# Attention's probability-times-value product moved from fp32 to split 16-bit operands, with finer PSUM hand-over

A Trainium2 kernel in raw Bass, reviewed for correctness before it was run.

## The reference

~~~python
import numpy as np
import jax
import jax.numpy as jnp
def _softmax(x, axis=-1):
    return jax.nn.softmax(x, axis=axis)
def _gelu(x):
    return jax.nn.gelu(x, approximate=True)
def _silu(x):
    return jax.nn.silu(x)
def _sigmoid(x):
    return jax.nn.sigmoid(x)
def _layernorm(x, axis=-1, eps=1e-05):
    m = jnp.mean(x, axis=axis, keepdims=True)
    v = jnp.var(x, axis=axis, keepdims=True)
    return (x - m) / jnp.sqrt(v + eps)
def _scatter_add(tgt, idx, src, axis=0):
    return tgt.at[idx].add(src)
def _segment_sum(src, seg, n):
    return jax.ops.segment_sum(src, seg, n)
kernel_name = 'mk_xattn_ffn_d1_seqx_r4_939086'
def setup_inputs(seed: int=0):
    np.random.seed(seed)
    _w = jnp.asarray
    def _rec_inputs():
        import jax
        import jax.numpy as jnp
        _rk = jax.random.key(seed)
        x = -0.0002928 + 1 * jax.random.normal(jax.random.fold_in(_rk, 1), (16, 128, 256), jnp.float32)
        _lenS = 128 - jax.random.randint(jax.random.fold_in(_rk, 7), (16,), 0, max(1, 128 // 4) + 1, jnp.int32)
        _lenS2 = 128 - jax.random.randint(jax.random.fold_in(_rk, 8), (16,), 0, max(1, 128 // 4) + 1, jnp.int32)
        _ctx_1024P = jax.random.normal(jax.random.fold_in(_rk, 11), (16, 16, 256), jnp.float32)
        _ctx_1024c = jax.random.dirichlet(jax.random.fold_in(_rk, 511), 0.3 * jnp.ones((16,), jnp.float32), (16, 128))
        _ctx_1024t = jnp.einsum('bsk,bkd->bsd', _ctx_1024c, _ctx_1024P)
        _ctx_1024t = _ctx_1024t * jax.lax.rsqrt(jnp.mean(jnp.square(_ctx_1024t)) + 1e-12) * 0.953939
        ctx_1024 = -1.39393e-06 + 0.999914 * (_ctx_1024t + 0.3 * jax.random.normal(jax.random.fold_in(_rk, 611), (16, 128, 256), jnp.float32))
        return (x, ctx_1024)
    x, ctx_1024 = _rec_inputs()
    def _L0_xattn_setup():
        import jax, jax.numpy as jnp
        import numpy as np
        D_MODEL = 256
        N_HEAD = 16
        D_HEAD = D_MODEL // N_HEAD
        key = jax.random.key(seed)
        ks = jax.random.split(key, 6)
        B, L, M = (2, 512, 512)
        q = jax.random.normal(ks[0], (B, L, D_MODEL), dtype=jnp.float32)
        kv = jax.random.normal(ks[1], (B, L, D_MODEL), dtype=jnp.float32)
        mem = jax.random.normal(ks[2], (B, M, D_MODEL), dtype=jnp.float32)
        s = 1.0 / np.sqrt(D_MODEL)
        w_q = jax.random.normal(ks[3], (D_MODEL, D_MODEL), dtype=jnp.float32) * s
        w_kv = jax.random.normal(ks[4], (D_MODEL, 2 * D_HEAD), dtype=jnp.float32) * s
        w_concat = jax.random.normal(ks[5], (D_MODEL, D_MODEL), dtype=jnp.float32) * s
        return {'q': q, 'kv': kv, 'mem': mem, 'w_q': w_q, 'w_kv': w_kv, 'w_concat': w_concat}
    _L0_xattn_all = _L0_xattn_setup()
    _L0_xattn_in = {k: v for k, v in _L0_xattn_all.items() if k in ('w_q', 'w_kv', 'w_concat')}
    del _L0_xattn_all
    def _L0_ffn_setup():
        import math
        import jax, jax.numpy as jnp
        import numpy as np
        HIDDEN = 256
        INTER = 1024
        EXPERTS = 8
        B, T = (4, 512)
        EPS = 1e-12
        CAP_FACTOR = 1.0
        MIN_CAP = 4
        def layer_norm(x, g, b, eps=EPS):
            m = jnp.mean(x, axis=-1, keepdims=True)
            v = jnp.var(x, axis=-1, keepdims=True)
            return (x - m) * jax.lax.rsqrt(v + eps) * g + b
        def top1_gate(x, wg, capacity):
            logits = x @ wg
            gates = jax.nn.softmax(logits, axis=-1)
            E = wg.shape[-1]
            idx = jnp.argmax(gates, axis=-1)
            mask1 = jax.nn.one_hot(idx, E, dtype=gates.dtype)
            locations = jnp.cumsum(mask1, axis=0) - mask1
            mask1 = mask1 * (locations < capacity).astype(gates.dtype)
            gates1_s = jnp.sum(gates * mask1, axis=-1)
            loc_s = jnp.sum(locations * mask1, axis=-1).astype(jnp.int32)
            loc_oh = jax.nn.one_hot(loc_s, capacity, dtype=gates.dtype)
            combine = gates1_s[:, None, None] * mask1[:, :, None] * loc_oh[:, None, :]
            dispatch = jax.lax.stop_gradient((combine > 0).astype(x.dtype))
            return (combine, dispatch)
        key = jax.random.key(seed)
        ks = jax.random.split(key, 8)
        s = 0.02
        return {'x': jax.random.normal(ks[0], (B, T, HIDDEN), jnp.float32), 'attn_nw': jnp.ones((HIDDEN,), jnp.float32), 'attn_nb': jnp.zeros((HIDDEN,), jnp.float32), 'wg': jax.random.normal(ks[1], (HIDDEN, EXPERTS), jnp.float32) * s, 'inter_w': jax.random.normal(ks[2], (EXPERTS, HIDDEN, INTER), jnp.float32) * s, 'inter_b': jnp.zeros((EXPERTS, INTER), jnp.float32), 'output_w': jax.random.normal(ks[3], (EXPERTS, INTER, HIDDEN), jnp.float32) * s, 'output_b': jnp.zeros((EXPERTS, HIDDEN), jnp.float32), 'res_inter_w': jax.random.normal(ks[4], (HIDDEN, INTER), jnp.float32) * s, 'res_inter_b': jnp.zeros((INTER,), jnp.float32), 'res_output_w': jax.random.normal(ks[5], (INTER, HIDDEN), jnp.float32) * s, 'res_output_b': jnp.zeros((HIDDEN,), jnp.float32), 'res_coef': jax.random.normal(ks[6], (HIDDEN, 2), jnp.float32) * s}
    _L0_ffn_all = _L0_ffn_setup()
    _L0_ffn_in = {k: v for k, v in _L0_ffn_all.items() if k in ('attn_nw', 'attn_nb', 'wg', 'inter_w', 'inter_b', 'output_w', 'output_b', 'res_inter_w', 'res_inter_b', 'res_output_w', 'res_output_b', 'res_coef')}
    del _L0_ffn_all
    return {'x': x, 'ctx_1024': ctx_1024, 'L0_xattn_w_q': _L0_xattn_in['w_q'], 'L0_xattn_w_kv': _L0_xattn_in['w_kv'], 'L0_xattn_w_concat': _L0_xattn_in['w_concat'], 'L0_ffn_attn_nw': _L0_ffn_in['attn_nw'], 'L0_ffn_attn_nb': _L0_ffn_in['attn_nb'], 'L0_ffn_wg': _L0_ffn_in['wg'], 'L0_ffn_inter_w': _L0_ffn_in['inter_w'], 'L0_ffn_inter_b': _L0_ffn_in['inter_b'], 'L0_ffn_output_w': _L0_ffn_in['output_w'], 'L0_ffn_output_b': _L0_ffn_in['output_b'], 'L0_ffn_res_inter_w': _L0_ffn_in['res_inter_w'], 'L0_ffn_res_inter_b': _L0_ffn_in['res_inter_b'], 'L0_ffn_res_output_w': _L0_ffn_in['res_output_w'], 'L0_ffn_res_output_b': _L0_ffn_in['res_output_b'], 'L0_ffn_res_coef': _L0_ffn_in['res_coef']}
def reference(x, ctx_1024, L0_xattn_w_q, L0_xattn_w_kv, L0_xattn_w_concat, L0_ffn_attn_nw, L0_ffn_attn_nb, L0_ffn_wg, L0_ffn_inter_w, L0_ffn_inter_b, L0_ffn_output_w, L0_ffn_output_b, L0_ffn_res_inter_w, L0_ffn_res_inter_b, L0_ffn_res_output_w, L0_ffn_res_output_b, L0_ffn_res_coef):
    import jax
    import jax.numpy as jnp
    def _L0_xattn_ref(q, kv, mem, w_q, w_kv, w_concat):
        import jax, jax.numpy as jnp
        import numpy as np
        D_MODEL = 256
        N_HEAD = 16
        D_HEAD = D_MODEL // N_HEAD
        B, L, D = q.shape
        c = jnp.concatenate([mem, kv], axis=1)
        qh = (q @ w_q).reshape(B, L, N_HEAD, D_HEAD).transpose(0, 2, 1, 3)
        kvp = c @ w_kv
        k, v = (kvp[..., :D_HEAD], kvp[..., D_HEAD:])
        attn_score = jnp.einsum('bhid,bjd->bhij', qh, k) / np.sqrt(D_HEAD)
        attn_prob = jax.nn.softmax(attn_score, axis=-1)
        out = jnp.einsum('bhij,bjd->bhid', attn_prob, v)
        out = out.transpose(0, 2, 1, 3).reshape(B, L, D)
        return out @ w_concat
    def _L0_ffn_ref(x, attn_nw, attn_nb, wg, inter_w, inter_b, output_w, output_b, res_inter_w, res_inter_b, res_output_w, res_output_b, res_coef):
        import math
        import jax, jax.numpy as jnp
        import numpy as np
        HIDDEN = 256
        INTER = 1024
        EXPERTS = 8
        B, T = (4, 512)
        EPS = 1e-12
        CAP_FACTOR = 1.0
        MIN_CAP = 4
        def layer_norm(x, g, b, eps=EPS):
            m = jnp.mean(x, axis=-1, keepdims=True)
            v = jnp.var(x, axis=-1, keepdims=True)
            return (x - m) * jax.lax.rsqrt(v + eps) * g + b
        def top1_gate(x, wg, capacity):
            logits = x @ wg
            gates = jax.nn.softmax(logits, axis=-1)
            E = wg.shape[-1]
            idx = jnp.argmax(gates, axis=-1)
            mask1 = jax.nn.one_hot(idx, E, dtype=gates.dtype)
            locations = jnp.cumsum(mask1, axis=0) - mask1
            mask1 = mask1 * (locations < capacity).astype(gates.dtype)
            gates1_s = jnp.sum(gates * mask1, axis=-1)
            loc_s = jnp.sum(locations * mask1, axis=-1).astype(jnp.int32)
            loc_oh = jax.nn.one_hot(loc_s, capacity, dtype=gates.dtype)
            combine = gates1_s[:, None, None] * mask1[:, :, None] * loc_oh[:, None, :]
            dispatch = jax.lax.stop_gradient((combine > 0).astype(x.dtype))
            return (combine, dispatch)
        Bx, Tx, M = x.shape
        S = Bx * Tx
        E = wg.shape[-1]
        capacity = max(MIN_CAP, math.ceil(S / E * CAP_FACTOR))
        residual = x.reshape(S, M)
        attn_out = layer_norm(residual, attn_nw, attn_nb)
        combine, dispatch = top1_gate(attn_out, wg, capacity)
        dispatched = jnp.einsum('sec,sm->ecm', dispatch, attn_out)
        h = jax.nn.gelu(jnp.einsum('ecm,emi->eci', dispatched, inter_w) + inter_b[:, None, :], approximate=True)
        expert_out = jnp.einsum('eci,eim->ecm', h, output_w) + output_b[:, None, :]
        moe_out = jnp.einsum('sec,ecm->sm', combine, expert_out)
        rh = jax.nn.gelu(attn_out @ res_inter_w + res_inter_b, approximate=True)
        res_mlp_out = rh @ res_output_w + res_output_b
        coef = jax.nn.softmax(attn_out @ res_coef, axis=-1)
        out = res_mlp_out * coef[:, :1] + moe_out * coef[:, 1:]
        out = out + residual
        return out.reshape(Bx, Tx, M)
    x = x + _L0_xattn_ref(_layernorm(x, axis=-1), ctx_1024, ctx_1024, L0_xattn_w_q, L0_xattn_w_kv, L0_xattn_w_concat)
    x = x + _L0_ffn_ref(_layernorm(x, axis=-1), L0_ffn_attn_nw, L0_ffn_attn_nb, L0_ffn_wg, L0_ffn_inter_w, L0_ffn_inter_b, L0_ffn_output_w, L0_ffn_output_b, L0_ffn_res_inter_w, L0_ffn_res_inter_b, L0_ffn_res_output_w, L0_ffn_res_output_b, L0_ffn_res_coef)
    return x
_drawn_inputs = setup_inputs
def setup_inputs(seed=0):
    import zlib
    import numpy as np
    out = dict(_drawn_inputs(seed))
    spreads = {'L0_ffn_attn_nw': (1.0, 0.6),
     'L0_ffn_attn_nb': (0.0, 0.8),
     'L0_ffn_inter_b': (0.0, 0.8),
     'L0_ffn_output_b': (0.0, 0.8),
     'L0_ffn_res_inter_b': (0.0, 0.8),
     'L0_ffn_res_output_b': (0.0, 0.96)}
    factors = {'L0_ffn_wg': 8.0,
     'L0_ffn_inter_w': 8.0,
     'L0_ffn_output_w': 8.0,
     'L0_ffn_res_coef': 6.85,
     'L0_ffn_res_inter_w': 2.911}
    for name, (base, spread) in spreads.items():
        noise = np.random.default_rng([zlib.crc32(name.encode()), seed]).standard_normal(out[name].shape)
        drawn = base * np.exp(spread * noise) if base else spread * noise
        out[name] = jnp.asarray(drawn.astype(out[name].dtype))
    for name, factor in factors.items():
        out[name] = (out[name] * factor).astype(out[name].dtype)
    return out
~~~

## The kernel before

This version passed the check below.

Parts that the change does not touch are left out, as marked.

~~~python
import concourse.bass as bass
from concourse import mybir
from contextlib import ExitStack
def xattn_moe_ffn_kernel(nc, x, ctx, w_q, w_kv, w_c, nw, nb, wg, inter_w, inter_b, output_w, output_b,
                         res_inter_w, res_inter_b, res_output_w, res_output_b, res_coef, out):
    f32 = mybir.dt.float32
    bf16 = mybir.dt.bfloat16
    u32 = mybir.dt.uint32
    ALU = mybir.AluOpType
    ACT = mybir.ActivationFunctionType
    AX = mybir.AxisListType.X
    P = 128
    NBATCH, L, D = x.shape
    S = NBATCH * L
    DH = w_kv.shape[1] // 2
    NH = D // DH
    E, _, F = inter_w.shape
    KC = D // P
    FC = F // P
    T = 2
    UT = T * P
    U = S // UT
    CAP = -(-S // E)
    assert CAP == UT and L == P and KC == 2
    N = U + E
    REP = 6
    QPART = (0, 0, 0, 1, 1, 2)
    KPART = (0, 1, 2, 0, 1, 0)
    KS = REP * DH
    NG = E + 2
    G = 4 * T
    HG = NH // 4
    C2 = FC // 2
    NAO = 3
    NPS = 8
    SETS = 4
    SCALE = float(DH) ** -0.5
    ROW = D + 2
    R_RES, R_NW, R_NB = E * FC, E * FC + FC, E * FC + FC + KC
    NVEC = R_NB + KC
    x_v = x.rearrange("(u t) p d -> u p t d", t=T)
    ctx_v = ctx.rearrange("(u t) p d -> u p t d", t=T)
    out_v = out.rearrange("(b p) d -> b p d", p=P)
    dram_q = nc.dram_tensor("dram_q", [2, 3, D, UT], bf16).ap()
    disp = nc.dram_tensor("dispatched", [E * CAP + S, ROW], f32).ap()
    PERIOD = 32.0
    steps = []
    def add(time, *step):
        steps.append((time, len(steps), step))
    add(-200, "small")
    for u in range(U):
        own = PERIOD * u
        front = own - 2 * PERIOD if u != 1 else -30.0 - 24.0
        if u >= 1:
            add(front - PERIOD - 4, "load", u)
        add(front + 10, "ln1", u)
        add(front + 11, "xn", u)
        add(front + 23.0, "ctxT", u)
        add(front + 23.4, "xT", u)
        add(front + 23.8, "kv", u)
        add(front + 24.8, "q", u)
        add(front + 27.0, "vt", u)
        add(front + 28.5, "stack", u)
        for g, phase in enumerate((16.0, 16.1, 18.0, 18.1, 19.8, 21.0, 21.5, 22.0)):
            add(own - PERIOD + phase, "A", u, g)
        add(own - PERIOD + 26.1, "M", u)
        for g in range(G):
            add(own + 1.9 * g, "B", u, g)
            add(own + 1.9 * (g + 2) + 0.3, "PV", u, g)
        for b in range(T):
            add(own + 1.9 * (4 * b + 3 + 2) + 0.4, "o", u, b)
        add(own + 19.0, "oT", u)
        add(own + 20.0, "proj", u)
        add(own + 20.4, "ln2", u)
        add(own + 25.0, "core", u)
        add(own + 27.0, "gate", u)
        add(own + 31.0, "loc", u)
        add(own + PERIOD + 15.0 if u + 1 < U else own + 31.1, "gw", u)
        mlp = own + PERIOD
        for c, phase in enumerate((17.6, 19.1, 20.9, 27.1)):
            add(mlp + phase, "up", u, c)
        mlp += PERIOD
        for t in range(T):
            for q in range(4):
                add(mlp + 1.9 * (4 * t + q) + 0.6, "down", u, t, q)
    add(-180, "wload", -1)
# ... lines 87 to 102 left out
    with ExitStack() as ex:
        def sb(name, shape, dt, stack=ex):
            return stack.enter_context(nc.sbuf_tensor(name, shape, dt))
# ... lines 106 to 153 left out
        gs1 = sb("gs1", [P, T], f32)
        gw = sb("gw", [P, T], f32)
        att = ex.enter_context(ExitStack())
        ctxs = sb("ctxs", [P, 2, T, D], f32, att)
        xn = sb("xn", [P, T, D], f32, att)
        ctxT = sb("ctxT", [P, KC, UT], f32, att)
        xT = sb("xT", [P, KC, UT], f32, att)
        wq = sb("wq", [P, KC, D], f32, att)
        wkv = sb("wkv", [P, KC, 64], f32, att)
        wc = sb("wc", [P, KC, D], f32, att)
        qres = sb("qres", [P, KC, UT], f32, att)
        qpart = sb("qpart", [P, 3, KC, UT], bf16, att)
        kv32 = sb("kv32", [64, UT], f32, att)
        kres = sb("kres", [DH, UT], f32, att)
        kpart = sb("kpart", [DH, 3, UT], bf16, att)
        v32 = sb("v32", [P, 2, T, DH + 1], f32, att)
        qstack = sb("qstack", [KS + 2, 2, NH, UT], bf16, att)
        kstack = sb("kstack", [KS + 2, 2, UT], bf16, att)
        smax = sb("smax", [P, T * NH], f32, att)
        nmax = sb("nmax", [T * NH, 2, P], bf16, att)
        p32 = sb("p32", [P, NPS, 4, P], f32, att)
        o_rec = sb("o_rec", [P, T, NH], f32, att)
        o_rows = sb("o_rows", [P, T, D], f32, att)
        oT_s = sb("oT", [P, KC, UT], f32, att)
        att.close()
        w1e += [sb(f"w1e{i}", [P, KC, F], f32) for i in range(2, SETS)]
        w2e += [sb(f"w2e{i}", [P, FC, D], f32) for i in range(2, SETS)]
        drow = sb("drow", [P, E, T, ROW], f32)
        rowid = sb("rowid", [P, E, T], u32)
        outb = sb("outb", [P, E, D], f32)
        def weights(n):
            return (w1r, w2r) if n < U else (w1e[(n - U) % SETS], w2e[(n - U) % SETS])
        def two(a):
            return a[:, :].rearrange("p (k t) -> p k t", k=KC)
        mbank = [ex.enter_context(nc.psum_tensor(f"mbank{i}", [P, 512], f32)) for i in range(2)]
        sbank = [ex.enter_context(nc.psum_tensor(f"sbank{i}", [P, 512], f32)) for i in range(2)]
        ubank = [ex.enter_context(nc.psum_tensor(f"ubank{i}", [P, 2, UT], f32)) for i in range(2)]
        pbank = [ex.enter_context(nc.psum_tensor(f"pbank{i}", [P, NH, 32], f32)) for i in range(2)]
        sems = {}
        def sem(name):
            if name not in sems:
                sems[name] = ex.enter_context(nc.semaphore(name))
            return sems[name]
        RING = {"m": mbank, "s": sbank, "u": ubank, "p": pbank}
        FREED = {
            "vec": ("vec_ready", lambda: 1),
            "ctxT": ("ctx_copied", lambda u: u + 1), "xT": ("x_copied", lambda u: u + 1),
            "q": ("q_resid", lambda u: u + 1), "kv": ("kv_copied", lambda u: u + 1),
            "vt": ("v_ready", lambda u: u + 1), "M": ("m_split", lambda u: u + 1),
            "oT": ("oT_copied", lambda u: u + 1), "proj": ("x1_ready", lambda u: u + 1),
            "cT": ("ao_ready", lambda n: n + 1), "lg": ("gate_read", lambda u: u + 1),
            "loc": ("loc_read", lambda u: u + 1), "down": ("down_read", lambda n, t: T * n + t + 1),
            "A": ("a_read", lambda u, g: G * u + g + 1), "B": ("b_exp", lambda u, g: G * u + g + 1),
            "up": ("gelu_done", lambda n, c: 2 * (C2 * n + c + 1)),
            "PV": ("o_ready", lambda u, b: T * u + b + 1),
        }
        def uses(kind, *k):
            if kind == "small":
                return [("m", "vec")]
            if kind in ("ctxT", "xT", "q", "kv", "vt", "M", "oT", "proj", "loc"):
                return [("m", kind) + k]
            if kind == "core":
                return [("m", "cT") + k]
            if kind == "ein":
                return [("m", "cT", U + k[0])]
            if kind == "gate":
                return [("m", "lg") + k]
            if kind == "down":
                return [("m", "down") + k[:2]] if k[2] == 0 else []
            if kind in ("A", "B"):
                return [("s", kind) + k]
            if kind == "up":
                return [("u", "up") + k]
            if kind == "PV":
                return [("p", "PV", k[0], k[1] // HG)] if k[1] % HG == 0 else []
            return []
        place, before_it, held = {}, {}, {ring: [] for ring in RING}
        for step in plan:
            for ring, *key in uses(*step):
                key, line = tuple(key), held[ring]
                place[key] = RING[ring][len(line) % 2]
                before_it[key] = line[-2] if len(line) >= 2 else None
                line.append(key)
        block = ex.enter_context(nc.Block())
        @block.sync
        def _(sp):
            def small():
                sp.dma_start(xs[:, 0:T, :], x_v[0]).then_inc(sem("x_in0"), 16)
                sp.dma_start(ctxs[:, 0, :, :], ctx_v[0]).then_inc(sem("ctx_in0"), 16)
                sp.wait_ge(sem("wkv_zero"), 1)
                for part in range(2):
                    sp.dma_start(wkv[:, :, 32 * part:32 * part + DH],
                                 w_kv[:, part * DH:(part + 1) * DH].rearrange("(k p) n -> p k n", p=P))\
                      .then_inc(sem("wkv_in"), 16)
                sp.dma_start(wq[:, :, :], w_q.rearrange("(k p) n -> p k n", p=P)).then_inc(sem("wq_in"), 16)
# ... lines 249 to 305 left out
            def maxima(u):
                sp.wait_ge(sem("m_split"), u + 1)
                for b in range(T):
                    for part in range(2):
                        sp.dma_start(qstack[KS + part:KS + part + 1, u % 2, :, b * P:(b + 1) * P],
                                     nmax[b * NH:(b + 1) * NH, part, :]).then_inc(sem(f"m_in{u % 2}"), 16)
            def expert_in(e):
                if e == 0:
# ... lines 314 to 330 left out
        def _(pool):
            done = [0]
            def own(ins):
                done[0] += 1
                ins.then_inc(sem("pool_step"), 1)
                pool.wait_ge(sem("pool_step"), done[0])
            def small():
                own(pool.memset(ident[:, :], 0.0))
                pool.affine_select(out=ident[:, :], in_=ident[:, :], compare_op=ALU.not_equal, fill=1.0, base=0,
# ... lines 340 to 346 left out
                pool.iota(past[:, :], [[P, NBATCH]], base=E * CAP, channel_multiplier=1,
                          allow_small_or_imprecise_dtypes=True).then_inc(sem("route_const"), 1)
                own(pool.iota(tokid[:, :], [[P, NBATCH]], base=0, channel_multiplier=1,
                              allow_small_or_imprecise_dtypes=True))
                pool.iota(desc[:, :, :], [[0, T], [-1, E]], base=E, channel_multiplier=0,
                          allow_small_or_imprecise_dtypes=True).then_inc(sem("route_const"), 1)
                pool.memset(zrow[:, :, 0:D], 0.0).then_inc(sem("zrow_ready"), 1)
                pool.iota(zrow[:, :, D], [[P, 2 * T]], base=S, channel_multiplier=1,
                          allow_small_or_imprecise_dtypes=True).then_inc(sem("zrow_ready"), 1)
                pool.memset(zrow[:, :, D + 1], 0.0).then_inc(sem("zrow_ready"), 1)
            def ln1(u):
                c = slice(T * u, T * u + T)
                pool.wait_ge(sem("ln1_var"), u + 1)
# ... lines 360 to 368 left out
            def k_parts(u):
# ... lines 370 to 374 left out
                own(pool.tensor_copy(kpart[:, 1, :], kres[:, :]))
                pool.tensor_tensor(kpart[:, 2, :], kres[:, :], kpart[:, 1, :], ALU.subtract).then_inc(sem("k_parts"), 1)
            def ln2(u):
                c = slice(T * u, T * u + T)
# ... lines 379 to 429 left out
        def _(pe):
            def claim(*key):
                earlier = before_it[key]
                if earlier is not None:
                    name, count = FREED[earlier[0]]
                    pe.wait_ge(sem(name), count(*earlier[1:]))
                return place[key]
            def transposes(dst, src, done):
                for kc in range(KC):
                    for t in range(T):
                        o = kc * UT + t * P
                        last = nc.tensor.transpose(dst[:, o:o + P], src[:, t, kc * P:(kc + 1) * P], ident[:, :])
                last.then_inc(sem(done), 1)
            def product(dst, w, v):
                for kc in range(len(w)):
                    last = nc.tensor.matmul(dst, w[kc], v[kc], start=(kc == 0), stop=(kc == len(w) - 1))
                return last
            def chunks(a, cols=slice(None)):
                return [a[:, kc, cols] for kc in range(KC)]
            def small():
                pe.wait_ge(sem("ident_ready"), 1)
                pe.wait_ge(sem("vec_in"), 64)
                b = claim("vec")
                nc.tensor.transpose(b[:, 0:NVEC], vrow[0:NVEC, :], ident[0:NVEC, 0:NVEC]).then_inc(sem("vec_done"), 1)
            def tr_ctx(u):
                pe.wait_ge(sem("ident_ready"), 1)
                pe.wait_ge(sem(f"ctx_in{u % 2}"), 16 * (u // 2 + 1))
                transposes(claim("ctxT", u), ctxs[:, u % 2, :, :], "ctxT_done")
            def tr_x(u):
                pe.wait_ge(sem("xn_ready"), u + 1)
                transposes(claim("xT", u), xn, "xT_done")
            def kv(u):
                if u == 0:
                    pe.wait_ge(sem("wkv_in"), 32)
                b = claim("kv", u)
                pe.wait_ge(sem("ctx_copied"), u + 1)
                product(b[0:64, 0:UT], chunks(wkv), chunks(ctxT)).then_inc(sem("kv_done"), 1)
            def q(u):
                if u == 0:
                    pe.wait_ge(sem("wq_in"), 16)
                b = claim("q", u)
                pe.wait_ge(sem("x_copied"), u + 1)
                for m in range(KC):
                    last = product(b[:, m * UT:(m + 1) * UT], chunks(wq, slice(m * P, (m + 1) * P)), chunks(xT))
                last.then_inc(sem("q_done"), 1)
            def vt(u):
                b = claim("vt", u)
                pe.wait_ge(sem("kv_copied"), u + 1)
                for t in range(T):
                    last = nc.tensor.transpose(b[:, 32 * t:32 * t + 32], kv32[32:64, t * P:(t + 1) * P],
                                               ident[32:64, 32:64])
                last.then_inc(sem("v_done"), 1)
            def score_max(u, g):
                r, bs = u % 2, slice((g // HG) * P, (g // HG + 1) * P)
                if g == 0:
                    pe.wait_ge(sem(f"stack_in{r}"), 12 * 16 * (u // 2 + 1))
                b = claim("A", u, g)
                for i in range(4):
                    last = nc.tensor.matmul(b[:, i * P:(i + 1) * P], qstack[0:KS, r, 4 * (g % HG) + i, bs],
                                            kstack[0:KS, r, bs], start=True, stop=True)
                last.then_inc(sem("a_done"), 1)
            def max_rows(u):
                b = claim("M", u)
                pe.wait_ge(sem("a_read"), G * (u + 1))
                nc.tensor.transpose(b[0:T * NH, 0:P], smax[:, :], ident[:, :]).then_inc(sem("m_done"), 1)
            def scores_T(u, g):
                r, bs = u % 2, slice((g // HG) * P, (g // HG + 1) * P)
                if g == 0:
                    pe.wait_ge(sem(f"m_in{r}"), 4 * 16 * (u // 2 + 1))
                b = claim("B", u, g)
                hs = 4 * (g % HG)
                nc.tensor.matmul(b[:, :], kstack[:, r, bs], qstack[:, r, hs:hs + 4, bs], start=True, stop=True)\
                    .then_inc(sem("b_done"), 1)
            def weigh(u, g):
                k, t = G * u + g, g // HG
                if g % HG == 0:
                    claim("PV", u, t)
                b = place["PV", u, t]
                if g == 0:
                    pe.wait_ge(sem("v_ready"), u + 1)
                pe.wait_ge(sem("b_exp"), k + 1)
                for i in range(4):
                    last = nc.tensor.matmul(b[:, 4 * (g % HG) + i, 0:DH + 1], p32[:, k % NPS, i, :],
                                            v32[:, u % 2, t, :], start=True, stop=True)
                last.then_inc(sem("pv_done"), 1)
            def oT(u):
                b = claim("oT", u)
                pe.wait_ge(sem("o_ready"), T * (u + 1))
                transposes(b, o_rows, "oT_done")
            def proj(u):
                if u == 0:
                    pe.wait_ge(sem("wc_in"), 16)
                b = claim("proj", u)
                pe.wait_ge(sem("oT_copied"), u + 1)
                for t in range(T):
                    last = product(b[:, t * D:(t + 1) * D], chunks(oT_s, slice(t * P, (t + 1) * P)), chunks(wc))
                last.then_inc(sem("proj_done"), 1)
            def cT(u):
                b = claim("cT", u)
                pe.wait_ge(sem("core_ready"), u + 1)
                transposes(b, core[:, u % 2, :, 0:D], "cT_done")
            def lg(u):
                if u == 0:
                    pe.wait_ge(sem("wg_in"), 32)
                b = claim("lg", u)
                pe.wait_ge(sem("ao_ready"), u + 1)
                for t in range(T):
                    last = product(b[:, t * NG:(t + 1) * NG], chunks(ao[:, u % NAO, :, :], slice(t * P, (t + 1) * P)),
                                   chunks(wg_raw))
                last.then_inc(sem("lg_done"), 1)
            def loc(u):
                b = claim("loc", u)
                if u == 0:
                    pe.wait_ge(sem("route_const"), 5)
                pe.wait_ge(sem("onehot_ready"), u + 1)
                for t in range(T):
                    o = b[:, t * E:(t + 1) * E]
                    nc.tensor.matmul(o, tri[:, :], onehot[:, t, :], start=True, stop=False)
                    last = nc.tensor.matmul(o, ones[:, :], running[:, T * u + t, :], start=False, stop=True)
                last.then_inc(sem("loc_done"), 1)
            def ein(e):
                b = claim("cT", U + e)
                pe.wait_ge(sem(f"drow_in{e}"), 16)
                transposes(b, drow[:, e, :, 0:D], "cT_done")
            def up(n, c):
                w1 = weights(n)[0]
                if c == 0:
                    pe.wait_ge(sem("ao_ready"), n + 1)
                    if n == 0:
                        pe.wait_ge(sem("wr_in"), 32)
                    if n >= U:
                        e = n - U
                        pe.wait_ge(sem(f"we_in{e % SETS}"), 32 * (e // SETS + 1))
                b = claim("up", n, c)
                for j in range(2):
                    f = 2 * c + j
                    last = product(b[:, j, :], chunks(w1, slice(f * P, (f + 1) * P)), chunks(ao[:, n % NAO, :, :]))
                last.then_inc(sem("up_done"), 1)
            def down(n, t, q):
                w2 = weights(n)[1]
                if q == 0:
                    claim("down", n, t)
                    pe.wait_ge(sem("gelu_done"), FC * (n + 1))
                b = place["down", n, t]
                for f in (2 * q, 2 * q + 1):
                    last = nc.tensor.matmul(b[:, 0:D], h[:, n % 2, f, t * P:(t + 1) * P], w2[:, f, :],
                                            start=(f == 0), stop=(f == FC - 1))
                if q == 3:
                    last.then_inc(sem("down_done"), 1)
            calls = {"small": small, "ctxT": tr_ctx, "xT": tr_x, "kv": kv, "q": q, "vt": vt, "A": score_max,
                     "M": max_rows, "B": scores_T, "PV": weigh, "oT": oT, "proj": proj, "core": cT, "gate": lg,
# ... lines 581 to 585 left out
        def _(act):
            def copy(dst, src, scale=1.0):
                return nc.scalar.activation(dst, src, ACT.Copy, scale=scale)
            def ctx_copy(u):
                act.wait_ge(sem("ctxT_done"), u + 1)
                if u >= 1:
                    act.wait_ge(sem("kv_done"), u)
                copy(ctxT[:, :, :], two(place["ctxT", u])).then_inc(sem("ctx_copied"), 1)
            def x_copy(u):
                act.wait_ge(sem("xT_done"), u + 1)
                if u >= 1:
                    act.wait_ge(sem("q_done"), u)
                copy(xT[:, :, :], two(place["xT", u])).then_inc(sem("x_copied"), 1)
            def kv_copy(u):
                act.wait_ge(sem("kv_done"), u + 1)
                if u >= 1:
                    act.wait_ge(sem("k_parts"), u)
                    act.wait_ge(sem("v_done"), u)
                copy(kv32[:, :], place["kv", u][0:64, 0:UT]).then_inc(sem("kv_copied"), 1)
            def q_first(u):
                act.wait_ge(sem("q_done"), u + 1)
                if u >= 1:
                    act.wait_ge(sem("q_spill"), 16 * u)
                copy(qpart[:, 0, :, :], two(place["q", u])).then_inc(sem("q_hi"), 1)
            def max_rows(u):
                act.wait_ge(sem("m_done"), u + 1)
                if u >= 1:
                    act.wait_ge(sem(f"m_in{(u - 1) % 2}"), 4 * 16 * ((u - 1) // 2 + 1))
                copy(nmax[:, 0, :], place["M", u][0:T * NH, 0:P], -1.0).then_inc(sem("m_hi"), 1)
            def scores_T(u, g):
                k = G * u + g
                act.wait_ge(sem("b_done"), k + 1)
                if k >= NPS:
                    act.wait_ge(sem("pv_done"), k - NPS + 1)
                nc.scalar.activation(p32[:, k % NPS, :, :], place["B", u, g][:, :].rearrange("p (h t) -> p h t", h=4),
                                     ACT.Exp, scale=SCALE).then_inc(sem("b_exp"), 1)
            def oT(u):
                act.wait_ge(sem("oT_done"), u + 1)
                if u >= 1:
                    act.wait_ge(sem("proj_done"), u)
                copy(oT_s[:, :, :], two(place["oT", u])).then_inc(sem("oT_copied"), 1)
            def affine(n):
                act.wait_ge(sem("cT_done"), n + 1)
                if n == 0:
                    act.wait_ge(sem("vec_ready"), 1)
                if n >= NAO:
                    act.wait_ge(sem("up_done"), C2 * (n - NAO + 1))
                    act.wait_ge(sem("lg_done"), min(n - NAO + 1, U))
                for kc in range(KC):
                    ins = nc.scalar.activation(ao[:, n % NAO, kc, :], place["cT", n][:, kc * UT:(kc + 1) * UT],
                                               ACT.Identity, bias=vecT[:, R_NB + kc:R_NB + kc + 1],
                                               scale=vecT[:, R_NW + kc:R_NW + kc + 1])
                ins.then_inc(sem("ao_ready"), 1)
            def gate_exp(u):
                act.wait_ge(sem("gate_read"), u + 1)
                if u >= 1:
                    act.wait_ge(sem("ge_read"), u)
                nc.scalar.activation(ge[:, :, :], gd[:, u % 2, :, :], ACT.Exp).then_inc(sem("gate_exp"), 1)
            def up(n, c):
                i = C2 * n + c
                act.wait_ge(sem("up_done"), i + 1)
                if n >= 2 and c == 0:
                    act.wait_ge(sem("down_done"), T * (n - 1))
                for j in range(2):
                    f = 2 * c + j
                    col = (R_RES if n < U else (n - U) * FC) + f
                    nc.scalar.activation(h[:, n % 2, f, :], place["up", n, c][:, j, :], ACT.Gelu_apprx_tanh,
                                         bias=vecT[:, col:col + 1]).then_inc(sem("gelu_done"), 1)
            calls = {"ctxT": ctx_copy, "xT": x_copy, "kv": kv_copy, "q": q_first, "M": max_rows, "B": scores_T,
                     "oT": oT, "core": affine, "ein": lambda e: affine(U + e), "gw": gate_exp, "up": up}
            for step in plan:
                if step[0] in calls:
                    calls[step[0]](*step[1:])
        @block.vector
        def _(dve):
            V = nc.vector
            done = [0]
            def own(ins):
                done[0] += 1
                ins.then_inc(sem("dve_step"), 1)
                return done[0]
            def after(n):
                dve.wait_ge(sem("dve_step"), n)
            def small():
                V.memset(wkv[:, :, DH:32], 0.0)
                V.memset(wkv[:, :, 32 + DH:64], 0.0).then_inc(sem("wkv_zero"), 1)
                own(V.memset(v32[:, :, :, DH:DH + 1], 1.0))
                own(V.memset(kstack[KS:KS + 2, :, :], 1.0))
            def vectors():
                dve.wait_ge(sem("vec_done"), 1)
                V.tensor_copy(vecT[:, :], place["vec",][:, 0:NVEC]).then_inc(sem("vec_ready"), 1)
            def norm_stats(mv, u):
                for i in range(T * u, T * u + T):
                    n = own(V.bn_stats(stats[:, i, :], xs[:, i, :]))
                after(n)
                for i in range(T * u, T * u + T):
                    n = own(V.bn_aggr(mv[:, i, :], stats[:, i, :]))
                after(n)
            def ln1(u):
                c = slice(T * u, T * u + T)
                dve.wait_ge(sem(f"x_in{u % 2}"), 16 * (u // 2 + 1))
                norm_stats(mv1, u)
                V.tensor_scalar(va1[:, c], mv1[:, c, 1], 1e-5, None, ALU.add).then_inc(sem("ln1_var"), 1)
                if u == 0:
                    vectors()
            def q_rest(u):
                dve.wait_ge(sem("q_hi"), u + 1)
                V.tensor_tensor(qres[:, :, :], two(place["q", u]), qpart[:, 0, :, :], ALU.subtract)\
                    .then_inc(sem("q_resid"), 1)
                dve.wait_ge(sem("q_resid"), u + 1)
                after(own(V.tensor_copy(qpart[:, 1, :, :], qres[:, :, :])))
                V.tensor_tensor(qpart[:, 2, :, :], qres[:, :, :], qpart[:, 1, :, :], ALU.subtract)\
                    .then_inc(sem("q_parts"), 1)
            def vt(u):
                dve.wait_ge(sem("v_done"), u + 1)
                if u >= 2:
                    dve.wait_ge(sem("pv_done"), G * (u - 1))
                V.tensor_copy(v32[:, u % 2, :, 0:DH], place["vt", u][:, 0:32 * T]
                              .rearrange("p (t d) -> p t d", t=T)[:, :, 0:DH]).then_inc(sem("v_ready"), 1)
            def score_max(u, g):
                if u >= 1 and g == 0:
                    dve.wait_ge(sem("m_done"), u)
                dve.wait_ge(sem("a_done"), G * u + g + 1)
                V.reduce_max(smax[:, 4 * g:4 * g + 4], place["A", u, g][:, :].rearrange("p (h t) -> p h t", h=4), AX)\
                    .then_inc(sem("a_read"), 1)
            def max_rows(u):
                dve.wait_ge(sem("m_hi"), u + 1)
                V.scalar_tensor_tensor(out=nmax[:, 1, :], in0=place["M", u][0:T * NH, 0:P], scalar=-1.0,
                                       in1=nmax[:, 0, :], op0=ALU.mult, op1=ALU.subtract).then_inc(sem("m_split"), 1)
            def o(u, b):
                bank = place["PV", u, b]
                dve.wait_ge(sem("pv_done"), G * u + HG * (b + 1))
                if u >= 1 and b == 0:
                    dve.wait_ge(sem("oT_done"), u)
                after(own(V.reciprocal(o_rec[:, b, :], bank[:, :, DH])))
                V.tensor_tensor(o_rows[:, b, :].rearrange("p (h d) -> p h d", d=DH), bank[:, :, 0:DH],
                                o_rec[:, b, :].unsqueeze(2).broadcast_to([P, NH, DH]), ALU.mult)\
                    .then_inc(sem("o_ready"), 1)
            def proj(u):
                c = slice(T * u, T * u + T)
                dve.wait_ge(sem("proj_done"), u + 1)
                V.tensor_tensor(xs[:, c, :], xs[:, c, :], place["proj", u][:, :].rearrange("p (t d) -> p t d", t=T),
                                ALU.add).then_inc(sem("x1_ready"), 1)
            def ln2(u):
                c = slice(T * u, T * u + T)
                dve.wait_ge(sem("x1_ready"), u + 1)
                norm_stats(mv2, u)
                own(V.tensor_scalar(va2[:, c, 0], mv2[:, c, 1], 1e-5, None, ALU.add))
                V.tensor_scalar(va2[:, c, 1], mv2[:, c, 1], 1.0 + 1e-12, 1e-17, ALU.mult, ALU.add)\
                    .then_inc(sem("ln2_var"), 1)
            def normed(u):
                dve.wait_ge(sem("ln2_pow"), u + 1)
                if u >= 2:
                    dve.wait_ge(sem(f"disp_in{u % 2}"), 16 * T * (u // 2))
                for t in range(T):
                    i = T * u + t
                    ins = V.tensor_scalar(core[:, u % 2, t, 0:D], xs[:, i, :], mv2[:, i, 0:1], yy[:, i, 1:2],
                                          ALU.subtract, ALU.mult)
                ins.then_inc(sem("core_ready"), 1)
            def gate(u):
# ... lines 746 to 755 left out
                V.tensor_tensor(d[:, :, E:NG], L3[:, :, E:NG], gmax[:, :, 1:2].broadcast_to([P, T, 2]),
                                ALU.subtract).then_inc(sem("gate_read"), 1)
                dve.wait_ge(sem("gate_read"), u + 1)
                after(own(V.scalar_tensor_tensor(out=gkey[:, :, :], in0=d[:, :, 0:E], scalar=0.0, in1=desc[:, :, :],
# ... lines 760 to 771 left out
            def place_rows(u):
# ... lines 773 to 775 left out
                b = place["loc", u][:, 0:T * E].rearrange("p (t e) -> p t e", t=T)
                V.tensor_tensor(gloc[:, :, :], b, onehot[:, :, :], ALU.mult).then_inc(sem("loc_read"), 1)
                dve.wait_ge(sem("loc_read"), u + 1)
                after(own(V.reduce_sum(gl[:, :], gloc[:, :, :], AX)))
# ... lines 780 to 783 left out
            def gate_weight(u):
# ... lines 785 to 790 left out
                n = own(V.tensor_tensor(gw[:, :], ge[:, :, E + 1], grec[:, :, 1], ALU.mult))
                V.tensor_tensor(gs0[:, :], grec[:, :, 0], gkeep[:, u % 2, :], ALU.mult).then_inc(sem("ge_read"), 1)
                after(n)
                dve.wait_ge(sem("ge_read"), u + 1)
                V.tensor_tensor(core[:, u % 2, :, D + 1], gw[:, :], gs0[:, :], ALU.mult).then_inc(sem("slot_ready"), 1)
            def rowids(e):
                dve.wait_ge(sem(f"drow_in{e}"), 16)
                V.tensor_copy(rowid[:, e, :], drow[:, e, :, D]).then_inc(sem("rowid_ready"), 1)
            def down(n, t, q):
                if q < 3:
                    return
                dve.wait_ge(sem("down_done"), T * n + t + 1)
                b = place["down", n, t][:, 0:D]
                if n < U:
                    i = T * n + t
                    dve.wait_ge(sem("xs_ready"), i + 1)
                    V.scalar_tensor_tensor(out=xs[:, i, :], in0=b, scalar=coef0[:, i:i + 1], in1=xs[:, i, :],
                                           op0=ALU.mult, op1=ALU.add).then_inc(sem("down_read"), 1)
                else:
                    e = n - U
                    if t == 0:
                        dve.wait_ge(sem(f"outb_in{e}"), 16)
                    V.tensor_tensor(ytmp[:, t, :], b, outb[:, e, :], ALU.add).then_inc(sem("down_read"), 1)
                    dve.wait_ge(sem("down_read"), T * n + t + 1)
                    if e >= 2:
                        dve.wait_ge(sem(f"y_out{t}"), 16 * (e - 1))
                    V.tensor_scalar(yrow[:, e % 2, t, :], ytmp[:, t, :], drow[:, e, t, D + 1:ROW], None, ALU.mult)\
                        .then_inc(sem("y_ready"), 1)
            calls = {"small": small, "ln1": ln1, "q": q_rest, "vt": vt, "A": score_max, "M": max_rows, "o": o,
                     "proj": proj, "ln2": ln2, "core": normed, "gate": gate, "loc": place_rows, "gw": gate_weight,
                     "ein": rowids, "down": down}
            for step in plan:
                if step[0] in calls:
                    calls[step[0]](*step[1:])
_INS = ['x', 'ctx_1024', 'L0_xattn_w_q', 'L0_xattn_w_kv', 'L0_xattn_w_concat', 'L0_ffn_attn_nw', 'L0_ffn_attn_nb',
        'L0_ffn_wg', 'L0_ffn_inter_w', 'L0_ffn_inter_b', 'L0_ffn_output_w', 'L0_ffn_output_b', 'L0_ffn_res_inter_w',
        'L0_ffn_res_inter_b', 'L0_ffn_res_output_w', 'L0_ffn_res_output_b', 'L0_ffn_res_coef']
def kernel(**inputs):
    import numpy as _np
    import concourse.bacc as _bacc
    from concourse import mybir as _mybir
    from concourse.bass_utils import run_bass_kernel_spmd as _run
    nc = _bacc.Bacc("TRN2", target_bir_lowering=False, num_devices=1)
    arrays, args = {}, []
    for name in _INS:
        a = _np.ascontiguousarray(inputs[name])
        arrays[f"in_{name}"] = a
        args.append(nc.dram_tensor(f"in_{name}", a.shape, _mybir.dt.from_np(a.dtype), kind="ExternalInput").ap())
    nb, l, d = inputs['x'].shape
    args.append(nc.dram_tensor("out_rows", (nb * l + 512, d), _mybir.dt.float32, kind="ExternalOutput").ap())
# ... lines 841 to 844 left out
~~~

## The change

The PV product used fp32 operands on TensorE. This version writes each probability as a high and a low fp16 part and each value as three bf16 parts laid side by side with a column of ones, so two 16-bit matmuls per head replace the fp32 one. ScalarE takes the exponential twice, once to fp16 and once to fp32, and VectorE forms the low part. VectorE then sums the three value blocks and divides by the row sum. Each PV bank now holds eight heads, with four hand-overs per unit instead of two.

~~~diff
--- before.py
+++ after.py
@@ -4,8 +4,9 @@
 def xattn_moe_ffn_kernel(nc, x, ctx, w_q, w_kv, w_c, nw, nb, wg, inter_w, inter_b, output_w, output_b,
                          res_inter_w, res_inter_b, res_output_w, res_output_b, res_coef, out):
     f32 = mybir.dt.float32
     bf16 = mybir.dt.bfloat16
+    f16 = mybir.dt.float16
     u32 = mybir.dt.uint32
     ALU = mybir.AluOpType
     ACT = mybir.ActivationFunctionType
     AX = mybir.AxisListType.X
@@ -31,9 +32,10 @@
     G = 4 * T
     HG = NH // 4
     C2 = FC // 2
     NAO = 3
-    NPS = 8
+    NPS = 6
+    VW = 3 * DH + 1
     SETS = 4
     SCALE = float(DH) ** -0.5
     ROW = D + 2
     R_RES, R_NW, R_NB = E * FC, E * FC + FC, E * FC + FC + KC
@@ -66,10 +68,10 @@
         add(own - PERIOD + 26.1, "M", u)
         for g in range(G):
             add(own + 1.9 * g, "B", u, g)
             add(own + 1.9 * (g + 2) + 0.3, "PV", u, g)
-        for b in range(T):
-            add(own + 1.9 * (4 * b + 3 + 2) + 0.4, "o", u, b)
+        for b in range(G // 2):
+            add(own + 1.9 * (2 * b + 1 + 2) + 0.4, "o", u, b)
         add(own + 19.0, "oT", u)
         add(own + 20.0, "proj", u)
         add(own + 20.4, "ln2", u)
         add(own + 25.0, "core", u)
@@ -165,15 +167,19 @@
         qpart = sb("qpart", [P, 3, KC, UT], bf16, att)
         kv32 = sb("kv32", [64, UT], f32, att)
         kres = sb("kres", [DH, UT], f32, att)
         kpart = sb("kpart", [DH, 3, UT], bf16, att)
-        v32 = sb("v32", [P, 2, T, DH + 1], f32, att)
+        vparts = sb("vparts", [P, 2, T, VW], bf16, att)
+        vres = sb("vres", [P, T, DH], f32, att)
         qstack = sb("qstack", [KS + 2, 2, NH, UT], bf16, att)
         kstack = sb("kstack", [KS + 2, 2, UT], bf16, att)
         smax = sb("smax", [P, T * NH], f32, att)
         nmax = sb("nmax", [T * NH, 2, P], bf16, att)
-        p32 = sb("p32", [P, NPS, 4, P], f32, att)
-        o_rec = sb("o_rec", [P, T, NH], f32, att)
+        p32 = sb("p32", [P, 2, 4, P], f32, att)
+        p_hi = sb("p_hi", [P, NPS, 4, P], f16, att)
+        p_lo = sb("p_lo", [P, NPS, 4, P], f16, att)
+        o_rec = sb("o_rec", [P, 2, NH // 2], f32, att)
+        o_sum = sb("o_sum", [P, 2, NH // 2, DH], f32, att)
         o_rows = sb("o_rows", [P, T, D], f32, att)
         oT_s = sb("oT", [P, KC, UT], f32, att)
         att.close()
         w1e += [sb(f"w1e{i}", [P, KC, F], f32) for i in range(2, SETS)]
@@ -187,9 +193,9 @@
             return a[:, :].rearrange("p (k t) -> p k t", k=KC)
         mbank = [ex.enter_context(nc.psum_tensor(f"mbank{i}", [P, 512], f32)) for i in range(2)]
         sbank = [ex.enter_context(nc.psum_tensor(f"sbank{i}", [P, 512], f32)) for i in range(2)]
         ubank = [ex.enter_context(nc.psum_tensor(f"ubank{i}", [P, 2, UT], f32)) for i in range(2)]
-        pbank = [ex.enter_context(nc.psum_tensor(f"pbank{i}", [P, NH, 32], f32)) for i in range(2)]
+        pbank = [ex.enter_context(nc.psum_tensor(f"pbank{i}", [P, NH // 2, 64], f32)) for i in range(2)]
         sems = {}
         def sem(name):
             if name not in sems:
                 sems[name] = ex.enter_context(nc.semaphore(name))
@@ -198,15 +204,15 @@
         FREED = {
             "vec": ("vec_ready", lambda: 1),
             "ctxT": ("ctx_copied", lambda u: u + 1), "xT": ("x_copied", lambda u: u + 1),
             "q": ("q_resid", lambda u: u + 1), "kv": ("kv_copied", lambda u: u + 1),
-            "vt": ("v_ready", lambda u: u + 1), "M": ("m_split", lambda u: u + 1),
+            "vt": ("v_resid", lambda u: u + 1), "M": ("m_split", lambda u: u + 1),
             "oT": ("oT_copied", lambda u: u + 1), "proj": ("x1_ready", lambda u: u + 1),
             "cT": ("ao_ready", lambda n: n + 1), "lg": ("gate_read", lambda u: u + 1),
             "loc": ("loc_read", lambda u: u + 1), "down": ("down_read", lambda n, t: T * n + t + 1),
             "A": ("a_read", lambda u, g: G * u + g + 1), "B": ("b_exp", lambda u, g: G * u + g + 1),
             "up": ("gelu_done", lambda n, c: 2 * (C2 * n + c + 1)),
-            "PV": ("o_ready", lambda u, b: T * u + b + 1),
+            "PV": ("o_summed", lambda u, b: G // 2 * u + b + 1),
         }
         def uses(kind, *k):
             if kind == "small":
                 return [("m", "vec")]
@@ -224,9 +230,9 @@
                 return [("s", kind) + k]
             if kind == "up":
                 return [("u", "up") + k]
             if kind == "PV":
-                return [("p", "PV", k[0], k[1] // HG)] if k[1] % HG == 0 else []
+                return [("p", "PV", k[0], k[1] // 2)] if k[1] % 2 == 0 else []
             return []
         place, before_it, held = {}, {}, {ring: [] for ring in RING}
         for step in plan:
             for ring, *key in uses(*step):
@@ -500,22 +506,24 @@
                 hs = 4 * (g % HG)
                 nc.tensor.matmul(b[:, :], kstack[:, r, bs], qstack[:, r, hs:hs + 4, bs], start=True, stop=True)\
                     .then_inc(sem("b_done"), 1)
             def weigh(u, g):
-                k, t = G * u + g, g // HG
-                if g % HG == 0:
-                    claim("PV", u, t)
-                b = place["PV", u, t]
+                k = G * u + g
+                if g % 2 == 0:
+                    claim("PV", u, g // 2)
+                b = place["PV", u, g // 2]
                 if g == 0:
                     pe.wait_ge(sem("v_ready"), u + 1)
-                pe.wait_ge(sem("b_exp"), k + 1)
+                pe.wait_ge(sem("p_lo"), k + 1)
+                v = vparts[:, u % 2, g // HG, :]
                 for i in range(4):
-                    last = nc.tensor.matmul(b[:, 4 * (g % HG) + i, 0:DH + 1], p32[:, k % NPS, i, :],
-                                            v32[:, u % 2, t, :], start=True, stop=True)
+                    dst = b[:, 4 * (g % 2) + i, 0:VW]
+                    nc.tensor.matmul(dst, p_hi[:, k % NPS, i, :], v, start=True, stop=False)
+                    last = nc.tensor.matmul(dst, p_lo[:, k % NPS, i, :], v, start=False, stop=True)
                 last.then_inc(sem("pv_done"), 1)
             def oT(u):
                 b = claim("oT", u)
-                pe.wait_ge(sem("o_ready"), T * (u + 1))
+                pe.wait_ge(sem("o_ready"), G // 2 * (u + 1))
                 transposes(b, o_rows, "oT_done")
             def proj(u):
                 if u == 0:
                     pe.wait_ge(sem("wc_in"), 16)
@@ -614,12 +622,15 @@
                 copy(nmax[:, 0, :], place["M", u][0:T * NH, 0:P], -1.0).then_inc(sem("m_hi"), 1)
             def scores_T(u, g):
                 k = G * u + g
                 act.wait_ge(sem("b_done"), k + 1)
+                if k >= 2:
+                    act.wait_ge(sem("p_lo"), k - 1)
                 if k >= NPS:
                     act.wait_ge(sem("pv_done"), k - NPS + 1)
-                nc.scalar.activation(p32[:, k % NPS, :, :], place["B", u, g][:, :].rearrange("p (h t) -> p h t", h=4),
-                                     ACT.Exp, scale=SCALE).then_inc(sem("b_exp"), 1)
+                scores = place["B", u, g][:, :].rearrange("p (h t) -> p h t", h=4)
+                nc.scalar.activation(p_hi[:, k % NPS, :, :], scores, ACT.Exp, scale=SCALE).then_inc(sem("p_hi"), 1)
+                nc.scalar.activation(p32[:, k % 2, :, :], scores, ACT.Exp, scale=SCALE).then_inc(sem("b_exp"), 1)
             def oT(u):
                 act.wait_ge(sem("oT_done"), u + 1)
                 if u >= 1:
                     act.wait_ge(sem("proj_done"), u)
@@ -668,9 +679,9 @@
                 dve.wait_ge(sem("dve_step"), n)
             def small():
                 V.memset(wkv[:, :, DH:32], 0.0)
                 V.memset(wkv[:, :, 32 + DH:64], 0.0).then_inc(sem("wkv_zero"), 1)
-                own(V.memset(v32[:, :, :, DH:DH + 1], 1.0))
+                own(V.memset(vparts[:, :, :, 3 * DH:VW], 1.0))
                 own(V.memset(kstack[KS:KS + 2, :, :], 1.0))
             def vectors():
                 dve.wait_ge(sem("vec_done"), 1)
                 V.tensor_copy(vecT[:, :], place["vec",][:, 0:NVEC]).then_inc(sem("vec_ready"), 1)
@@ -699,10 +710,22 @@
             def vt(u):
                 dve.wait_ge(sem("v_done"), u + 1)
                 if u >= 2:
                     dve.wait_ge(sem("pv_done"), G * (u - 1))
-                V.tensor_copy(v32[:, u % 2, :, 0:DH], place["vt", u][:, 0:32 * T]
-                              .rearrange("p (t d) -> p t d", t=T)[:, :, 0:DH]).then_inc(sem("v_ready"), 1)
+                bank = place["vt", u][:, 0:32 * T].rearrange("p (t d) -> p t d", t=T)[:, :, 0:DH]
+                v = vparts[:, u % 2, :, :]
+                after(own(V.tensor_copy(v[:, :, 0:DH], bank)))
+                V.tensor_tensor(vres[:, :, :], bank, v[:, :, 0:DH], ALU.subtract).then_inc(sem("v_resid"), 1)
+                dve.wait_ge(sem("v_resid"), u + 1)
+                after(own(V.tensor_copy(v[:, :, DH:2 * DH], vres[:, :, :])))
+                V.tensor_tensor(v[:, :, 2 * DH:3 * DH], vres[:, :, :], v[:, :, DH:2 * DH], ALU.subtract)\
+                    .then_inc(sem("v_ready"), 1)
+            def low_part(u, g):
+                k = G * u + g
+                dve.wait_ge(sem("b_exp"), k + 1)
+                dve.wait_ge(sem("p_hi"), k + 1)
+                V.tensor_tensor(p_lo[:, k % NPS, :, :], p32[:, k % 2, :, :], p_hi[:, k % NPS, :, :], ALU.subtract)\
+                    .then_inc(sem("p_lo"), 1)
             def score_max(u, g):
                 if u >= 1 and g == 0:
                     dve.wait_ge(sem("m_done"), u)
                 dve.wait_ge(sem("a_done"), G * u + g + 1)
@@ -712,15 +735,18 @@
                 dve.wait_ge(sem("m_hi"), u + 1)
                 V.scalar_tensor_tensor(out=nmax[:, 1, :], in0=place["M", u][0:T * NH, 0:P], scalar=-1.0,
                                        in1=nmax[:, 0, :], op0=ALU.mult, op1=ALU.subtract).then_inc(sem("m_split"), 1)
             def o(u, b):
-                bank = place["PV", u, b]
-                dve.wait_ge(sem("pv_done"), G * u + HG * (b + 1))
+                bank, r, t = place["PV", u, b], b % 2, b // 2
+                dve.wait_ge(sem("pv_done"), G * u + 2 * (b + 1))
                 if u >= 1 and b == 0:
                     dve.wait_ge(sem("oT_done"), u)
-                after(own(V.reciprocal(o_rec[:, b, :], bank[:, :, DH])))
-                V.tensor_tensor(o_rows[:, b, :].rearrange("p (h d) -> p h d", d=DH), bank[:, :, 0:DH],
-                                o_rec[:, b, :].unsqueeze(2).broadcast_to([P, NH, DH]), ALU.mult)\
+                own(V.reciprocal(o_rec[:, r, :], bank[:, :, VW - 1]))
+                V.tensor_reduce(o_sum[:, r, :, :], bank[:, :, 0:3 * DH].rearrange("p h (a d) -> p h d a", a=3), AX,
+                                ALU.add).then_inc(sem("o_summed"), 1)
+                dve.wait_ge(sem("o_summed"), G // 2 * u + b + 1)
+                V.tensor_tensor(o_rows[:, t, r * P:(r + 1) * P].rearrange("p (h d) -> p h d", d=DH),
+                                o_sum[:, r, :, :], o_rec[:, r, :].unsqueeze(2).broadcast_to([P, NH // 2, DH]), ALU.mult)\
                     .then_inc(sem("o_ready"), 1)
             def proj(u):
                 c = slice(T * u, T * u + T)
                 dve.wait_ge(sem("proj_done"), u + 1)
@@ -815,9 +841,9 @@
                     if e >= 2:
                         dve.wait_ge(sem(f"y_out{t}"), 16 * (e - 1))
                     V.tensor_scalar(yrow[:, e % 2, t, :], ytmp[:, t, :], drow[:, e, t, D + 1:ROW], None, ALU.mult)\
                         .then_inc(sem("y_ready"), 1)
-            calls = {"small": small, "ln1": ln1, "q": q_rest, "vt": vt, "A": score_max, "M": max_rows, "o": o,
+            calls = {"small": small, "ln1": ln1, "q": q_rest, "vt": vt, "A": score_max, "M": max_rows, "B": low_part, "o": o,
                      "proj": proj, "ln2": ln2, "core": normed, "gate": gate, "loc": place_rows, "gw": gate_weight,
                      "ein": rowids, "down": down}
             for step in plan:
                 if step[0] in calls:
~~~

## The check

The check is the build for the chip, then a run in the instruction-level simulator with its race detector on. The run must end, and the outputs must be finite and agree with the reference within bounds. The ways it can end:

A. it passes
B. a data race: two accesses to the same memory (SBUF, PSUM or DRAM) that nothing orders, a PSUM bank conflict among them
C. a semaphore race: a wait that different increments can meet, or an increment or clear that is not ordered with a wait and can change what the wait sees
D. deadlock or hang: instructions wait on each other for ever, whether the build finds the cycle, the simulator stops, or the run times out
E. NaN or inf turns up in an output or on the way
F. wrong values: finite, but they differ from the reference by more than the check allows
G. a read of memory that was never written or still holds another tile's data, or an access out of bounds
H. the build refuses the kernel: no space, an operand or instruction that the hardware rules do not allow, or a check of the builder such as low-precision accumulation
I. the chip stops the program with an error

## The review, before the run

**Probability buffers.** `p32` now has two slots. ScalarE overwrites slot `k % 2` after `act.wait_ge(sem("p_lo"), k - 1)`, which means `low_part` 0..k-2 are done, so the reader of that slot has finished. `p_hi[k % 6]` was last read by `weigh(k-6)`, and `pv_done >= k - NPS + 1 = k-5` covers it. `p_lo[k % 6]` has no wait of its own against `weigh(k-6)`. VectorE waits for `b_exp >= k+1`, though, and ScalarE made that increment after its `pv_done` wait. PE waits only on `p_lo >= k+1`; `low_part` waited on `p_hi` and `b_exp`, so PE also follows the `p_hi` write.

**Score banks.** Both activations read the bank. `b_exp`, which frees it, sits on the second one.

**Value parts.** `vt(u)` waits for `pv_done >= 8(u-1)`, so all of unit u-2 is consumed before its slot is rewritten. `v_resid` is on the second and last PSUM read, so freeing the "vt" bank there is right. Each read-after-write has a wait. `vres` is rewritten only after the next unit's `after(own(...))`.

**PV banks.** `[P, 8, 64]` fp32 is exactly 2 KiB. Group g goes to bank g//2 at positions 4*(g%2)+i. With g = 4t + 2r + (g%2) the head is 8r + position, which matches `o_rows[:, t, r*P:(r+1)*P]`. Each head's start and accumulate matmuls are adjacent, so a later start in the same bank clears bits only of finished groups (the skill's PSUM page makes the zero region the whole bank). Columns 0:49 are written and only those are read.

**Release and counts.** There are 4 `o` steps per unit: `o_summed` is 4u+b+1, `oT` waits `o_ready >= 4(u+1)`, and `o` waits `pv_done >= 8u+2(b+1)`. All agree.

**`o` without a wait right after the reciprocal.** The reciprocal is covered by `o_summed` on the later VectorE reduce. The passing version already relies on this: `normed` writes two `core` halves and increments only on the last. Reuse of `o_rec[r]` and `o_sum[r]` by step b+2 is separated by the `o_summed` wait of step b+1.

**Deadlock.** Every new wait points backward in the plan or follows PE → ScalarE → VectorE inside one B step. PV(k) comes 1.9*2+0.3 after B(k). The claim for bank b comes at 1.9(2b+2)+0.3, after `o(b-2)` at 1.9(2b-1)+0.4. PV(k-6) precedes B(k), across units too.

**Space.** `p32`+`p_hi`+`p_lo` = 4096+6144+6144 = 16384 bytes, the old `p32` size. The rest adds about 1.2 KiB to a 62 KiB region. The big tensors, as far as they can be inferred, total well under the usable 208 KiB.

**Aliasing with expert buffers.** `drow`, `rowid` and `outb` now fall on `p32`, `p_hi` and `p_lo`. The guarding waits are in left-out lines. A wait on the last `proj_done` or `pv_done` stays sufficient. A stale wait on `o_ready` with the old count would not, but nothing shown suggests one, and `wc` in the same region already needs a wait past the projection.

**Numerics.** The maximum is subtracted, so p is at most about 1. The fp16 low part has quantum 2^-24, giving an error near 3e-8 against row sums of about 1 or more. Three bf16 parts carry about 24 bits of v. This is at the fp32 level, so routing flips are unlikely.

**Least trust.** Two builder questions stand out: a matmul with fp16 stationary and bf16 moving operands, and the positional order in `V.tensor_reduce(..., AX, ALU.add)`. Neither operand is fp32, and each has its own load, so mixing is plausible. The axis-third order matches `reduce_max` and `reduce_sum`. The 4-D reduce pattern `[P, 8, 16, 3]` is legal, with one PSUM input.

Chances: A 79%, B 4%, C 1%, D 2%, E 1%, F 3%, G 1%, H 8%, I 1%.

Forecast: A

## The result

The version passed the check. It also gave the right result on a Trainium2 chip.

## Why

The run passed, so the builder took every operand. That includes the two points the review left open: an fp16 stationary operand against bf16 moving data, and `V.tensor_reduce(..., AX, ALU.add)` over a permuted PSUM view. The variants below that would break it are not run.

**Exponential slots.** `p32` has two slots. Before group k, ScalarE waits with `act.wait_ge(sem("p_lo"), k - 1)`. The slot's last reader is `low_part` of group k-2, which brings `p_lo` to exactly k-1. A wait for k-2 would let ScalarE overwrite values VectorE may still be subtracting.

**Six-slot buffers.** `p_hi` is protected by `act.wait_ge(sem("pv_done"), k - NPS + 1)`: `weigh` of group k-6 is the call that brings the count to k-5. `p_lo` gets the same protection through a chain. VectorE writes it after `b_exp >= k+1`, and ScalarE makes that increment only after its own `pv_done` wait.

**Score bank.** The bank is read twice, and `b_exp` frees it. Because `b_exp` is on the second activation, both reads precede the next matmul into the bank. Swapping the two activations with their increments would free it with one read to go.

**PV bank.** `FREED` uses `G // 2 * u + b + 1`, which is 4u+b+1, and the plan has four `o` steps per unit. Leaving the old factor `T` would make the threshold too low from unit 1 on. `o_summed` is on the reduce, the last PSUM read.

**Accumulation.** Each head issues `start=True, stop=False` and then `start=False, stop=True` back to back. No other head opens a group in that bank between the two. Issuing all high parts first would let a later start clear the earlier heads' bits, and their low parts would then replace the sums; the skill's PSUM page gives the zero region as the whole 2 KiB bank.

**VectorE order in `o`.** No wait directly follows the reciprocal. The reduce follows it on the same engine, and the division waits for `o_summed`, the reduce's increment. The earlier passing version relied on the same rule in `normed`, where only the last of two writes to `core` increments `core_ready`.

**Progress.** For one group the code order is `B` and then `PV`, 4.1 plan units later. TensorE's `weigh(k)` waits for VectorE's `low_part(k)`, which waits for ScalarE, which waits for TensorE's earlier `scores_T(k)`. ScalarE's other waits are for `low_part(k-2)` and `weigh(k-6)`, and the plan places both before `B` of k.

**Numbers.** VectorE subtracts the stored fp16 value, so `p_lo` also corrects the rounding of `p_hi`. What remains is at most about 2^-24 for p up to 1, provided the row maximum is subtracted and fp16 subnormals are kept. The ones column passes through the same two matmuls, so numerator and row sum use the same probabilities. Three bf16 parts hold about 24 bits of v.

**Not settled.** The expert buffers reuse the memory of the closed attention buffers, and the waits that guard them are in lines left out. The run shows only that they sufficed. Neither the actual error nor any gain in speed is printed.

## On a chip

The skill's VectorE page reports stale same-engine reads on silicon when neither a wait nor another VectorE instruction separates write and read. In `o` both the reduce and the `o_summed` wait stand between the reciprocal and its use, and the run on the Trainium2 chip was right here.

## The review in hindsight

The forecast was right. The deciding step was tracing each reused slot to its last reader with numbers, above all "VectorE waits for `b_exp >= k+1`, though, and ScalarE made that increment after its `pv_done` wait", which covers a buffer that has no reuse wait of its own.

One sentence is incomplete. "`drow`, `rowid` and `outb` now fall on `p32`, `p_hi` and `p_lo`" gives no sizes. If the allocator packs the tensors in order, the four late weight tensors take 32768 bytes, so `drow` begins inside `qstack` and covers `kstack`, `smax` and `nmax` before it reaches `p32` and part of `p_hi`. The old `p32` lay in the same stretch, so "now" marks new names, not new reuse. The conclusion did not depend on it. The "error near 3e-8" is low by a factor of two for p between a half and one, where the bound is 2^-24, about 6e-8; that is still at the fp32 level.

The 8% on H was a fair reserve, since nothing printed stated that fp16 and bf16 operands may be mixed.

## What to carry to other kernels

When a buffer is split or its slot count changes, find the last reader of every slot on each engine and check that a wait, direct or through a chain, has a threshold no lower than the count that reader produces. When hand-overs become finer, recompute every release, wait and final count, because an old factor can give a threshold that is met too early. When one PSUM bank holds several accumulating groups, keep each group's start and continuation together, since a start clears the accumulate bits of the whole bank in the quadrants it writes. Put the release increment on the last instruction that reads the bank, and check that every other read of it is ordered before that one.
